# A change to a kernel

A Trainium2 kernel in raw Bass. Each change is traced through the code before it is run; then its result is given, and at the end why.

## The inputs

From the reference program:

~~~python
kernel_name = 'mk_adaln_attn_ffn_d1_seqx_r8_ee9bc7'
~~~

The reference program's inputs, by name, type and shape:

~~~text
x: float32 [8, 128, 512]
condB_codebook: float32 [8]
itok_B_0_7: int32 [8]
L0_cond_weight: float32 [512, 512]
L0_cond_scale_log: float32 [512, 4, 1]
L0_cond_lora_A: float32 [64, 512]
L0_cond_lora_B: float32 [512, 64]
L0_attn_Wqkv: float32 [512, 384]
L0_attn_bqkv: float32 [384]
L0_attn_Wo: float32 [128, 512]
L0_attn_bo: float32 [512]
L0_cond2_W: float32 [512, 512]
L0_cond2_Wr: float32 [8, 512]
L0_cond2_A: float32 [8, 16, 512]
L0_cond2_B: float32 [8, 512, 16]
L0_ffn_qweight: int32 [512, 512]
L0_ffn_scale: float32 []
L0_ffn_zero_point: float32 []
L0_ffn_bias: float32 [512]
~~~

## The kernel

This version passes the check below.

~~~python
from contextlib import ExitStack
import concourse.bass as bass
from concourse import mybir
F32 = mybir.dt.float32
F32R = mybir.dt.float32r
I32 = mybir.dt.int32
U32 = mybir.dt.uint32
ALU = mybir.AluOpType
ACT = mybir.ActivationFunctionType
AX = mybir.AxisListType
P = 128
def block_kernel(nc, small_in, lora_in, hl_t, x_t, cond_w, q_t, moe_w, wo_t, exp_b, wqkv, ffn_bias, lang, out):
    BATCH, SEQ, C = out.shape
    CT = C // P
    HALVES = 2
    TPH = BATCH // HALVES
    HT = TPH * SEQ
    PAIRS = BATCH // 2
    PT = 2 * SEQ
    D = wo_t.shape[2]
    RANK = P // 2
    E, R = 8, 16
    ER = E * R
    HL = hl_t.shape[2]
    LEVELS = 8
    CUTS = LEVELS - 1
    GROUPS = CT * CT
    SOFTMAX_SCALE = float(D) ** -0.5
    LORA_SCALE = 32.0 / 64.0
    CUT_GAIN = 2.0 ** 40
    LANG_BIAS = 5.0
    EXPERT_SCALE = 32.0 / 16.0
    CODEBOOK_FLOOR = 1e-8
    WARM_UP = 13
    FILL = 3
    X_LOADS = ("x0", "x0", "x1", "x1", "x2", "x2", "x2", "x2")
    HL_PARTS = ((0, 1), (2, 3), (4,), (5, 6, 7))
    assert SEQ == P and D == P and ER == P and HL == ER + E and HT == 512 and C == 512
    assert x_t.shape == (PAIRS, P, CT, PT)
    with ExitStack() as ctx:
        def sb(name, shape, dt=F32):
            return ctx.enter_context(nc.sbuf_tensor(name, shape, dt))
        def sem(name):
            return ctx.enter_context(nc.semaphore(name))
        SMALL = small_in.shape[1]
        small = sb("small", [P, SMALL])
        cb, ffn_scal = small[:, 0:LEVELS], small[:, LEVELS:LEVELS + 1]
        zero_point = small[:, LEVELS + 1:LEVELS + 2]
        qkv_bias, bo_col = small[:, LEVELS + 2:LEVELS + 5], small[:, LEVELS + 5:LEVELS + 5 + CT]
        scale = small[:, SMALL - GROUPS:SMALL]
        inv_scale = sb("inv_scale", [P, GROUPS])
        ffn_bias_bc = sb("ffn_bias_bc", [P, C])
        lang_i = sb("lang_i", [P, BATCH], I32)
        cb_tmp = sb("cb_tmp", [P, 4])
        levels = sb("levels", [P, LEVELS])
        cuts = sb("cuts", [P, CUTS])
        cut_bias = sb("cut_bias", [P, CUTS])
        ident = sb("ident", [P, P])
        ident_r = sb("ident_r", [P, P], F32R)
        lora = sb("lora", [P, 2, C])
        hlT = sb("hlT", [P, CT, HL])
        xT = sb("xT", [P, PAIRS, CT, PT])
        xT_hi = sb("xT_hi", [P, CT, BATCH * SEQ], F32R)
        xT_lo = sb("xT_lo", [P, CT, BATCH * SEQ], F32R)
        cond_n = sb("cond_n", [P, CT, C])
        q_i = sb("q_i", [P, CT, C], I32)
        moe = sb("moe", [P, CT, C])
        wqkv_n = sb("wqkv_n", [P, CT, 3 * D])
        split_a_hi = sb("split_a_hi", [P, CT, C], F32R)
        split_a_lo = sb("split_a_lo", [P, CT, C], F32R)
        split_b_hi = sb("split_b_hi", [P, CT, C], F32R)
        split_b_lo = sb("split_b_lo", [P, CT, C], F32R)
        G_hi = sb("G_hi", [P, CT, C], F32R)
        G_lo = sb("G_lo", [P, CT, C], F32R)
        wqkv_hi = sb("wqkv_hi", [P, CT, 3 * D], F32R)
        wqkv_lo = sb("wqkv_lo", [P, CT, 3 * D], F32R)
        expb = sb("expb", [P, CT, ER])
        expb_hi = sb("expb_hi", [P, CT, ER], F32R)
        expb_lo = sb("expb_lo", [P, CT, ER], F32R)
        woT = sb("woT", [P, CT, D])
        def as_tiles(ap):
            return ap.rearrange("p (t n) -> p t n", t=CT)
        woT_hi = as_tiles(sb("woT_hi", [P, C], F32R)[:, :])
        woT_lo = as_tiles(sb("woT_lo", [P, C], F32R)[:, :])
        ones = sb("ones", [P, P])
        ones_r = sb("ones_r", [P, P], F32R)
        bo_G = sb("bo_G", [P, C])
        bo_G_hi = sb("bo_G_hi", [P, C], F32R)
        bo_G_lo = sb("bo_G_lo", [P, C], F32R)
        bo_HL = sb("bo_HL", [P, HL])
        Bf_hi = sb("Bf_hi", [P, C], F32R)
        Bf_lo = sb("Bf_lo", [P, C], F32R)
        woG_hi = expb_hi[:, :, :].rearrange("p t n -> p (t n)")
        woG_lo = expb_lo[:, :, :].rearrange("p t n -> p (t n)")
        woHL = sb("woHL", [D, HL])
        boG = sb("boG", [P, C])
        y_bias = ffn_bias_bc
        hl_bias = sb("hl_bias", [P, HL])
        delta = sb("delta", [P, CT, C])
        cond_work = sb("cond_work", [P, 2, CT, C])
        level = cond_work[:, 0, :, :]
        beyond = [cond_work[:, 1, 2 * n:2 * n + 2, :].rearrange("p t n -> p (t n)") for n in range(2)]
        beyond.append(lora[:, :, :].rearrange("p a n -> p (a n)"))
        w_ffn = q_i[:, :, :].bitcast(F32)
        def place(ap, n):
            return ap[:, 2 * n:2 * n + 2, :]
        qT, kT = place(cond_n, 0), place(cond_n, 1)
        vT, v = place(delta, 0), place(delta, 1)
        probs, probsT = place(moe, 0), place(moe, 1)
        oT, gh = place(q_i, 0).bitcast(F32), place(q_i, 1).bitcast(F32)
        oT_hi, ghT_hi = place(split_a_hi, 0), place(split_a_hi, 1)
        oT_lo, ghT_lo = place(split_a_lo, 0), place(split_a_lo, 1)
        neg_max = sb("neg_max", [P, BATCH])
        row_sum = sb("row_sum", [P, BATCH])
        hl = sb("hl", [P, BATCH, HL])
        lang_f = sb("lang_f", [P, BATCH])
        lang_hot = sb("lang_hot", [P, BATCH, E])
        expert_no = sb("expert_no", [P, E])
        top = sb("top", [P, BATCH, 8])
        top_at = sb("top_at", [P, BATCH, 8], U32)
        top_exp = sb("top_exp", [P, BATCH])
        weight = sb("weight", [P, BATCH])
        gate = sb("gate", [P, BATCH, E])
        gate2 = sb("gate2", [P, BATCH, E])
        y_out = cond_work[:, :, :, :].rearrange("p a t c -> p (a t) c")
        EARLY = 7
        psum = [ctx.enter_context(nc.psum_tensor(f"psum{b}", [P, 512], F32)) for b in range(8)]
        LOADS = (["small", "lora_b", "lora_a", "hlT", "x0", "x1", "x2", "woT", "exp_b", "wqkv", "ffn_bias", "lang"]
                 + [f"{n}{o}" for n in ("q", "moe") for o in range(CT)] + ["cond_w0", "cond_w1"])
        loaded = {n: sem(f"ld_{n}") for n in LOADS}
        delta_done = sem("delta_done")
        G_done = sem("G_done")
        Bf_done = sem("Bf_done")
        woG_done = sem("woG_done")
        woHL_done = sem("woHL_done")
        boG_done = sem("boG_done")
        boHL_done = sem("boHL_done")
        xhl_done = sem("xhl_done")
        M_done = sem("M_done")
        qkvT_done = sem("qkvT_done")
        v_done = sem("v_done")
        scores_done = sem("scores_done")
        probsT_done = sem("probsT_done")
        oT_done = sem("oT_done")
        hl_done = sem("hl_done")
        ghT_done = sem("ghT_done")
        y_done = sem("y_done")
        moe_hi_ready = sem("moe_hi_ready")
        w_hi_ready = sem("w_hi_ready")
        expb_hi_ready = sem("expb_hi_ready")
        scale_ready = sem("scale_ready")
        level_set = sem("level_set")
        delta_ready = sem("delta_ready")
        beyond_ready = sem("beyond_ready")
        Bf_hi_ready = sem("Bf_hi_ready")
        woG_hi_ready = sem("woG_hi_ready")
        woT_hi_ready = sem("woT_hi_ready")
        xT_hi_ready = sem("xT_hi_ready")
        G_hi_ready = sem("G_hi_ready")
        hl_raw_ready = sem("hl_raw_ready")
        woHL_ready = sem("woHL_ready")
        boG_ready = sem("boG_ready")
        hl_bias_ready = sem("hl_bias_ready")
        wqkv_hi_ready = sem("wqkv_hi_ready")
        w_eff_hi_ready = sem("w_eff_hi_ready")
        M_hi_ready = sem("M_hi_ready")
        qkvT_ready = sem("qkvT_ready")
        v_ready = sem("v_ready")
        exp_ready = sem("exp_ready")
        probsT_ready = sem("probsT_ready")
        oT_ready = sem("oT_ready")
        oT_hi_ready = sem("oT_hi_ready")
        top_exp_ready = sem("top_exp_ready")
        ghT_hi_ready = sem("ghT_hi_ready")
        dve_step = sem("dve_step")
        levels_ready = sem("levels_ready")
        picks_ready = sem("picks_ready")
        cut_bias_ready = sem("cut_bias_ready")
        w_ready = sem("w_ready")
        w_lo_ready = sem("w_lo_ready")
        ident_r_ready = sem("ident_r_ready")
        norm_first_ready = sem("norm_first_ready")
        picked = sem("picked")
        G_lo_ready = sem("G_lo_ready")
        Bf_lo_ready = sem("Bf_lo_ready")
        woG_lo_ready = sem("woG_lo_ready")
        lang_hot_ready = sem("lang_hot_ready")
        inv_scale_ready = sem("inv_scale_ready")
        wd_ready = sem("wd_ready")
        w_eff_ready = sem("w_eff_ready")
        w_eff_lo_ready = sem("w_eff_lo_ready")
        bo_G_ready = sem("bo_G_ready")
        bo_HL_ready = sem("bo_HL_ready")
        M_lo_ready = sem("M_lo_ready")
        max_ready = sem("max_ready")
        probs_ready = sem("probs_ready")
        oT_lo_ready = sem("oT_lo_ready")
        logits_ready = sem("logits_ready")
        hl_read = sem("hl_read")
        top_diff_ready = sem("top_diff_ready")
        gh_ready = sem("gh_ready")
        ghT_lo_ready = sem("ghT_lo_ready")
        y_ready = sem("y_ready")
        pool_step = sem("pool_step")
        ident_ready = sem("ident_ready")
        ones_ready = sem("ones_ready")
        y_bias_ready = sem("y_bias_ready")
        wd_late_ready = sem("wd_late_ready")
        norm_late_ready = sem("norm_late_ready")
        level_late_set = sem("level_late_set")
        moe_lo_ready = sem("moe_lo_ready")
        expb_lo_ready = sem("expb_lo_ready")
        xT_lo_ready = sem("xT_lo_ready")
        woT_lo_ready = sem("woT_lo_ready")
        wqkv_ready = sem("wqkv_ready")
        hl_x_ready = sem("hl_x_ready")
        stored = sem("stored")
        block = ctx.enter_context(nc.Block())
        @block.sync
        def _(sp):
            def load(name, dst, src):
                sp.dma_start(dst, src).then_inc(loaded[name], 16)
            def load_proj_weights(o):
                load(f"q{o}", q_i[:, o, :], q_t[:, o, :])
                load(f"moe{o}", moe[:, o, :], moe_w[:, o, :])
            load("lora_b", lora[0:RANK, 0, :], lora_in[0:RANK, 0, :])
            load("small", small[:, :], small_in)
            load("cond_w0", cond_n[:, 0:2, :], cond_w[:, 0:2, :])
            load("hlT", hlT[:, :, :], hl_t)
            load("x0", xT[:, 0, :, :], x_t[0])
            load_proj_weights(0)
            load_proj_weights(1)
            load("cond_w1", cond_n[:, 2:4, :], cond_w[:, 2:4, :])
            load_proj_weights(2)
            load_proj_weights(3)
            load("x1", xT[:, 1, :, :], x_t[1])
            load("woT", woT[:, :, :], wo_t)
            load("exp_b", expb[:, :, :], exp_b)
            load("wqkv", wqkv_n[:, :, :], wqkv)
            load("x2", xT[:, 2:4, :, :].rearrange("p h t n -> p h (t n)"), x_t[2:4].rearrange("h p t n -> p h (t n)"))
            load("ffn_bias", ffn_bias_bc[:, :], ffn_bias.partition_broadcast(P))
            load("lang", lang_i[:, :], lang.partition_broadcast(P))
            for b in range(BATCH - 1):
                sp.wait_ge(y_ready, b + 1)
                sp.dma_start(out[b], y_out[:, b, :]).then_inc(stored, 16)
            b = BATCH - 1
            for n in range(2):
                sp.wait_ge(y_ready, b + n + 1)
                s = slice(n * C // 2, (n + 1) * C // 2)
                sp.dma_start(out[b, :, s], y_out[:, b, s]).then_inc(stored, 16)
            sp.wait_ge(stored, 16 * (BATCH + 1))
        def g_block(ap, g):
            return ap[:, g // CT, (g % CT) * P:(g % CT + 1) * P]
        def x_pair(pair):
            return slice(pair * PT, (pair + 1) * PT)
        def half(ap, h):
            return ap[:, 2 * h:2 * h + 2, :].rearrange("p t n -> p (t n)")
        def blocks(h):
            return cond_n[:, 2 * h:2 * h + 2, :].rearrange("p t (g n) -> p (t g) n", n=P)
        def nth(j, h):
            return CUTS * h + j
        @block.scalar
        def _(act):
            def rounded(hi, full, ready):
                act.activation(hi, full, ACT.Copy).then_inc(ready, 1)
            act.dma_start(lora[0:RANK, 1, :], lora_in[0:RANK, 1, :]).then_inc(loaded["lora_a"], 16)
            act.wait_ge(loaded["small"], 16)
            act.activation(scale, scale, ACT.Exp).then_inc(scale_ready, 1)
            def moe_hi(o):
                act.wait_ge(loaded[f"moe{o}"], 16)
                rounded(split_a_hi[:, o, :], moe[:, o, :], moe_hi_ready)
            def w_hi(o):
                act.wait_ge(w_ready, o + 1)
                rounded(split_b_hi[:, o, :], w_ffn[:, o, :], w_hi_ready)
            def set_level():
                act.wait_ge(ones_ready, 1)
                act.wait_ge(levels_ready, 1)
                act.activation(half(level, 0), ones[:, 0:1].to_broadcast([P, 2 * C]), ACT.Identity,
                               bias=levels[:, 0:1], scale=0.0).then_inc(level_set, 1)
            def beyond_cut(j, h):
                n = nth(j, h)
                if (j, h) == (0, 0):
                    act.wait_ge(norm_first_ready, 1)
                    act.wait_ge(cut_bias_ready, 1)
                elif j == 0:
                    act.wait_ge(norm_late_ready, 1)
                if n >= len(beyond):
                    act.wait_ge(picked, n - len(beyond) + 1)
                act.activation(beyond[n % len(beyond)], half(cond_n, h), ACT.Relu, bias=cut_bias[:, j:j + 1], scale=CUT_GAIN)\
                   .then_inc(beyond_ready, 1)
            def x_hi(pair):
                act.wait_ge(loaded[X_LOADS[2 * pair]], 16)
                act.wait_ge(loaded[X_LOADS[2 * pair + 1]], 16)
                rounded(xT_hi[:, :, x_pair(pair)], xT[:, pair, :, :], xT_hi_ready)
            def hl_raw(part, bank, at=0):
                ts = HL_PARTS[part]
                act.wait_ge(xhl_done, part + 1)
                act.activation(hl[:, ts[0]:ts[-1] + 1, :],
                               psum[bank][:, at:at + len(ts) * HL].rearrange("p (t n) -> p t n", t=len(ts)),
                               ACT.Copy).then_inc(hl_raw_ready, 1)
            def delta_out(o):
                act.wait_ge(delta_done, o + 1)
                act.activation(delta[:, o, :], psum[o][:, :], ACT.Copy, scale=LORA_SCALE).then_inc(delta_ready, 1)
            def w_eff_hi(o):
                act.wait_ge(w_eff_ready, o + 1)
                rounded(split_a_hi[:, o, :], level[:, o, :], w_eff_hi_ready)
            def wqkv_round(o):
                act.wait_ge(loaded["wqkv"], 16)
                rounded(wqkv_hi[:, o, :], wqkv_n[:, o, :], wqkv_hi_ready)
            delta_out(0)
            delta_out(1)
            set_level()
            delta_out(2)
            delta_out(3)
            beyond_cut(0, 0)
            beyond_cut(1, 0)
            moe_hi(1)
            w_hi(1)
            beyond_cut(2, 0)
            hl_raw(0, 4)
            moe_hi(2)
            w_hi(2)
            beyond_cut(3, 0)
            moe_hi(3)
            w_hi(3)
            beyond_cut(4, 0)
            x_hi(0)
            beyond_cut(5, 0)
            act.wait_ge(loaded["exp_b"], 16)
            rounded(expb_hi[:, 1:CT, :], expb[:, 1:CT, :], expb_hi_ready)
            beyond_cut(6, 0)
            for i in range(CT):
                act.wait_ge(G_done, i + 1)
                rounded(G_hi[:, i, :], psum[i][:, :], G_hi_ready)
            beyond_cut(0, 1)
            hl_raw(1, 5)
            beyond_cut(1, 1)
            act.wait_ge(woHL_done, 1)
            act.wait_ge(xhl_done, 3)
            act.activation(woHL[:, :], psum[6][:, 0:HL], ACT.Copy).then_inc(woHL_ready, 1)
            hl_raw(2, 6, HL)
            beyond_cut(2, 1)
            x_hi(1)
            act.wait_ge(Bf_done, 1)
            act.activation(Bf_hi[:, :], psum[4][:, :], ACT.Copy, scale=EXPERT_SCALE).then_inc(Bf_hi_ready, 1)
            wqkv_round(0)
            w_eff_hi(0)
            w_eff_hi(1)
            beyond_cut(3, 1)
            wqkv_round(1)
            beyond_cut(4, 1)
            wqkv_round(2)
            wqkv_round(3)
            beyond_cut(5, 1)
            beyond_cut(6, 1)
            act.wait_ge(loaded["woT"], 16)
            rounded(woT_hi, woT[:, :, :], woT_hi_ready)
            w_eff_hi(2)
            w_eff_hi(3)
            x_hi(2)
            x_hi(3)
            for i in range(CT):
                act.wait_ge(M_done, i + 1)
                act.activation(split_b_hi[:, i, 0:3 * D], psum[i][:, 0:3 * D], ACT.Copy).then_inc(M_hi_ready, 1)
            def qkv_out(h, which, bank, n):
                act.wait_ge(qkvT_done, n)
                if which == 2:
                    act.activation(vT[:, h, :], psum[bank][:, :], ACT.Copy).then_inc(qkvT_ready, 1)
                else:
                    act.activation((qT, kT)[which][:, h, :], psum[bank][:, :], ACT.Identity,
                                   bias=qkv_bias[:, which:which + 1]).then_inc(qkvT_ready, 1)
            def v_out(h, bank):
                act.wait_ge(v_done, h + 1)
                act.activation(v[:, h, :], psum[bank][:, :], ACT.Copy).then_inc(v_ready, 1)
            def exps(h, bank):
                act.wait_ge(max_ready, h + 1)
                for b in range(TPH):
                    n = TPH * h + b
                    act.activation(probs[:, h, b * P:(b + 1) * P], psum[bank][:, b * P:(b + 1) * P], ACT.Exp,
                                   bias=neg_max[:, n:n + 1], scale=SOFTMAX_SCALE,
                                   accum_out=row_sum[:, n:n + 1]).then_inc(exp_ready, 1)
            def probsT_out(h, bank):
                act.wait_ge(probsT_done, h + 1)
                act.activation(probsT[:, h, :], psum[bank][:, :], ACT.Copy).then_inc(probsT_ready, 1)
            def oT_out(h, bank):
                act.wait_ge(oT_done, h + 1)
                act.activation(oT[:, h, :], psum[bank][:, :], ACT.Identity, bias=qkv_bias[:, 2:3])\
                   .then_inc(oT_ready, 1)
                act.wait_ge(oT_ready, h + 1)
                act.activation(oT_hi[:, h, :], oT[:, h, :], ACT.Copy).then_inc(oT_hi_ready, 1)
            def top_exps(h):
                act.wait_ge(top_diff_ready, h + 1)
                act.activation(top_exp[:, TPH * h:TPH * (h + 1)], top_exp[:, TPH * h:TPH * (h + 1)], ACT.Exp)\
                   .then_inc(top_exp_ready, 1)
            def ghT_out(h, bank):
                act.wait_ge(ghT_done, h + 1)
                act.activation(ghT_hi[:, h, :], psum[bank][:, :], ACT.Copy).then_inc(ghT_hi_ready, 1)
            qkv_out(0, 0, 0, 1)
            qkv_out(0, 1, 1, 2)
            act.wait_ge(woG_done, 1)
            rounded(woG_hi, psum[3][:, :], woG_hi_ready)
            qkv_out(0, 2, 2, 3)
            act.wait_ge(boHL_done, 1)
            act.activation(hl_bias[:, :], psum[1][:, 0:HL], ACT.Copy).then_inc(hl_bias_ready, 1)
            exps(0, 3)
            qkv_out(1, 2, 0, 4)
            v_out(0, 2)
            act.wait_ge(boG_done, 1)
            act.activation(boG[:, :], psum[1][:, :], ACT.Copy).then_inc(boG_ready, 1)
            probsT_out(0, 3)
            qkv_out(1, 1, 2, 5)
            oT_out(0, 0)
            qkv_out(1, 0, 3, 6)
            top_exps(0)
            ghT_out(0, 1)
            exps(1, 0)
            v_out(1, 2)
            hl_raw(3, 3)
            probsT_out(1, 0)
            oT_out(1, 1)
            top_exps(1)
            ghT_out(1, 0)
        @block.gpsimd
        def _(pool):
            steps = [0]
            def alone(ins):
                steps[0] += 1
                ins.then_inc(pool_step, 1)
                pool.wait_ge(pool_step, steps[0])
            def rest(lo, full, hi, ready):
                pool.tensor_tensor(lo, full, hi, ALU.subtract).then_inc(ready, 1)
            alone(pool.memset(ident[:, :], 0.0))
            pool.affine_select(out=ident[:, :], in_=ident[:, :], compare_op=ALU.not_equal, fill=1.0,
                               base=0, pattern=[[-1, P]], channel_multiplier=1).then_inc(ident_ready, 1)
            pool.memset(ones[:, :], 1.0).then_inc(ones_ready, 1)
            for e in range(E):
                pool.memset(expert_no[:, e:e + 1], float(e)).then_inc(ident_ready, 1)
            def x_lo(pair):
                pool.wait_ge(xT_hi_ready, pair + 1)
                rest(xT_lo[:, :, x_pair(pair)], xT[:, pair, :, :], xT_hi[:, :, x_pair(pair)], xT_lo_ready)
            def wqkv_rest(o):
                pool.wait_ge(wqkv_hi_ready, o + 1)
                rest(wqkv_lo[:, o, :], wqkv_n[:, o, :], wqkv_hi[:, o, :], wqkv_ready)
            def moe_rest(o):
                pool.wait_ge(moe_hi_ready, o)
                rest(split_a_lo[:, o, :], moe[:, o, :], split_a_hi[:, o, :], moe_lo_ready)
            moe_rest(1)
            moe_rest(2)
            pool.wait_ge(picked, 3)
            moe_rest(3)
            pool.wait_ge(w_lo_ready, 3)
            pool.wait_ge(loaded["cond_w1"], 16)
            pool.wait_ge(delta_ready, CT)
            pool.tensor_tensor(cond_n[:, 2:4, :], cond_n[:, 2:4, :], delta[:, 2:4, :], ALU.add).then_inc(wd_late_ready, 1)
            pool.wait_ge(wd_late_ready, 1)
            pool.wait_ge(inv_scale_ready, 1)
            pool.tensor_tensor(blocks(1), blocks(1), inv_scale[:, GROUPS // 2:GROUPS].unsqueeze(2).to_broadcast(
                [P, GROUPS // 2, P]), ALU.mult).then_inc(norm_late_ready, 1)
            pool.tensor_copy(half(level, 1), levels[:, 0:1].to_broadcast([P, 2 * C])).then_inc(level_late_set, 1)
            pool.wait_ge(expb_hi_ready, 1)
            rest(expb_lo[:, 1:CT, :], expb[:, 1:CT, :], expb_hi[:, 1:CT, :], expb_lo_ready)
            x_lo(0)
            pool.wait_ge(w_eff_ready, 2)
            x_lo(1)
            wqkv_rest(0)
            pool.wait_ge(w_eff_lo_ready, 2)
            wqkv_rest(1)
            wqkv_rest(2)
            wqkv_rest(3)
            pool.wait_ge(w_eff_lo_ready, CT)
            pool.wait_ge(woT_hi_ready, 1)
            rest(woT_lo, woT[:, :, :], woT_hi, woT_lo_ready)
            x_lo(2)
            x_lo(3)
            def hl_x(part):
                ts = HL_PARTS[part]
                t = slice(ts[0], ts[-1] + 1)
                pool.wait_ge(hl_raw_ready, part + 1)
                pool.wait_ge(hl_bias_ready, 1)
                alone(pool.tensor_tensor(hl[:, t, :], hl[:, t, :],
                                         hl_bias[:, :].unsqueeze(1).to_broadcast([P, len(ts), HL]), ALU.add))
                pool.wait_ge(lang_hot_ready, 1)
                pool.tensor_tensor(hl[:, t, ER:HL], hl[:, t, ER:HL], lang_hot[:, t, :], ALU.add)\
                    .then_inc(hl_x_ready, 1)
            hl_x(0)
            hl_x(1)
            hl_x(2)
            pool.wait_ge(boG_ready, 1)
            pool.wait_ge(loaded["ffn_bias"], 16)
            pool.tensor_tensor(y_bias[:, :], boG[:, :], ffn_bias_bc[:, :], ALU.add).then_inc(y_bias_ready, 1)
            hl_x(3)
        @block.vector
        def _(dve):
            steps = [0]
            def mark(ins):
                steps[0] += 1
                ins.then_inc(dve_step, 1)
                return steps[0]
            def alone(ins):
                dve.wait_ge(dve_step, mark(ins))
            dve.wait_ge(loaded["small"], 16)
            mark(dve.tensor_reduce(cb_tmp[:, 0:1], cb, AX.X, ALU.max))
            alone(dve.tensor_reduce(cb_tmp[:, 1:2], cb, AX.X, ALU.min))
            alone(dve.tensor_scalar(cb_tmp[:, 1:2], cb_tmp[:, 1:2], -1.0, CODEBOOK_FLOOR, ALU.mult, ALU.max))
            alone(dve.tensor_tensor(cb_tmp[:, 2:3], cb_tmp[:, 0:1], cb_tmp[:, 1:2], ALU.max))
            alone(dve.reciprocal(cb_tmp[:, 3:4], cb_tmp[:, 2:3]))
            dve.tensor_scalar(levels[:, :], cb, cb_tmp[:, 3:4], None, ALU.mult).then_inc(levels_ready, 1)
            dve.tensor_scalar(psum[EARLY][:, 0:LEVELS], cb, cb_tmp[:, 3:4], None, ALU.mult).then_inc(picks_ready, 1)
            dve.wait_ge(levels_ready, 1)
            alone(dve.tensor_tensor(cuts[:, :], levels[:, 1:LEVELS], levels[:, 0:CUTS], ALU.add))
            cuts_at = mark(dve.tensor_scalar(cuts[:, :], cuts[:, :], 0.5, None, ALU.mult))
            dve.wait_ge(scale_ready, 1)
            dve.reciprocal(inv_scale[:, :], scale).then_inc(inv_scale_ready, 1)
            def bo_hl():
                dve.wait_ge(loaded["hlT"], 16)
                at = mark(dve.tensor_scalar(bo_HL[:, :], hlT[:, 0, :], bo_col[:, 0:1], None, ALU.mult))
                for c in range(1, CT):
                    dve.wait_ge(dve_step, at)
                    ins = dve.scalar_tensor_tensor(bo_HL[:, :], hlT[:, c, :], bo_col[:, c:c + 1], bo_HL[:, :],
                                                   ALU.mult, ALU.add)
                    if c == CT - 1:
                        ins.then_inc(bo_HL_ready, 1)
                    else:
                        at = mark(ins)
            def keep(j, op, k):
                return mark(dve.tensor_tensor(cuts[:, j:j + 1], cuts[:, j:j + 1], cuts[:, k:k + 1], op))
            def w_full(o):
                dve.wait_ge(loaded[f"q{o}"], 16)
                dve.tensor_scalar(w_ffn[:, o, :], q_i[:, o, :], zero_point, ffn_scal, ALU.subtract, ALU.mult)\
                   .then_inc(w_ready, 1)
            def w_lo(o):
                dve.wait_ge(w_hi_ready, o)
                dve.tensor_tensor(split_b_lo[:, o, :], w_ffn[:, o, :], split_b_hi[:, o, :], ALU.subtract)\
                   .then_inc(w_lo_ready, 1)
            def w_delta_first():
                dve.wait_ge(loaded["cond_w0"], 16)
                dve.wait_ge(delta_ready, 2)
                dve.tensor_tensor(cond_n[:, 0:2, :], cond_n[:, 0:2, :], delta[:, 0:2, :], ALU.add).then_inc(wd_ready, 1)
            def pick(j, h):
                n = nth(j, h)
                dve.wait_ge(beyond_ready, n + 1)
                if n == 0:
                    dve.wait_ge(picks_ready, 1)
                    dve.wait_ge(level_set, 1)
                elif j == 0:
                    dve.wait_ge(level_late_set, 1)
                else:
                    dve.wait_ge(picked, n)
                dve.copy_predicated(half(level, h), beyond[n % len(beyond)].bitcast(I32),
                                    psum[EARLY][:, j + 1:j + 2].to_broadcast([P, 2 * C])).then_inc(picked, 1)
            def w_eff(o):
                dve.wait_ge(picked, nth(CUTS - 1, o // 2) + 1)
                for g in range(CT * o, CT * (o + 1)):
                    ins = dve.scalar_tensor_tensor(g_block(level, g), g_block(level, g), scale[:, g:g + 1],
                                                   g_block(delta, g), ALU.mult, ALU.add)
                ins.then_inc(w_eff_ready, 1)
            def w_eff_lo(o):
                dve.wait_ge(w_eff_hi_ready, o + 1)
                dve.tensor_tensor(split_a_lo[:, o, :], level[:, o, :], split_a_hi[:, o, :], ALU.subtract)\
                   .then_inc(w_eff_lo_ready, 1)
            def G_rest(i):
                dve.wait_ge(G_hi_ready, i + 1)
                dve.tensor_tensor(G_lo[:, i, :], psum[i][:, :], G_hi[:, i, :], ALU.subtract).then_inc(G_lo_ready, 1)
            dve.wait_ge(dve_step, cuts_at)
            keep(1, ALU.min, 3)
            keep(5, ALU.max, 3)
            kept = keep(4, ALU.max, 3)
            dve.wait_ge(ident_ready, 1)
            dve.tensor_copy(ident_r[:, :], ident[:, :]).then_inc(ident_r_ready, 1)
            dve.wait_ge(dve_step, kept)
            keep(0, ALU.min, 1)
            keep(2, ALU.max, 1)
            keep(4, ALU.min, 5)
            kept = keep(6, ALU.max, 5)
            dve.wait_ge(dve_step, kept)
            alone(dve.tensor_tensor(cuts[:, 2:3], cuts[:, 2:3], cuts[:, 3:4], ALU.min))
            dve.tensor_scalar(cut_bias[:, :], cuts[:, :], -CUT_GAIN, None, ALU.mult).then_inc(cut_bias_ready, 1)
            w_delta_first()
            dve.wait_ge(wd_ready, 1)
            dve.wait_ge(inv_scale_ready, 1)
            dve.tensor_tensor(blocks(0), blocks(0), inv_scale[:, 0:GROUPS // 2].unsqueeze(2).to_broadcast(
                [P, GROUPS // 2, P]), ALU.mult).then_inc(norm_first_ready, 1)
            w_full(0)
            pick(0, 0)
            w_full(1)
            pick(1, 0)
            w_lo(1)
            w_full(2)
            pick(2, 0)
            w_lo(2)
            w_full(3)
            pick(3, 0)
            w_lo(3)
            pick(4, 0)
            pick(5, 0)
            pick(6, 0)
            for i in range(CT):
                G_rest(i)
            pick(0, 1)
            pick(1, 1)
            w_eff(0)
            w_eff(1)
            dve.wait_ge(Bf_hi_ready, 1)
            dve.scalar_tensor_tensor(Bf_lo[:, :], psum[4][:, :], EXPERT_SCALE, Bf_hi[:, :], ALU.mult, ALU.subtract)\
               .then_inc(Bf_lo_ready, 1)
            pick(2, 1)
            pick(3, 1)
            w_eff_lo(0)
            w_eff_lo(1)
            pick(4, 1)
            pick(5, 1)
            pick(6, 1)
            w_eff(2)
            w_eff(3)
            w_eff_lo(2)
            w_eff_lo(3)
            for i in range(CT):
                dve.wait_ge(M_hi_ready, i + 1)
                dve.tensor_tensor(split_b_lo[:, i, 0:3 * D], psum[i][:, 0:3 * D], split_b_hi[:, i, 0:3 * D],
                                  ALU.subtract).then_inc(M_lo_ready, 1)
            dve.wait_ge(loaded["lang"], 16)
            alone(dve.tensor_copy(lang_f[:, :], lang_i[:, :]))
            dve.wait_ge(ident_ready, 1 + E)
            alone(dve.tensor_tensor(lang_hot[:, :, :], lang_f[:, :].unsqueeze(2).to_broadcast([P, BATCH, E]),
                                    expert_no[:, :].unsqueeze(1).to_broadcast([P, BATCH, E]), ALU.is_equal))
            dve.tensor_scalar(lang_hot[:, :, :], lang_hot[:, :, :], LANG_BIAS, None, ALU.mult).then_inc(lang_hot_ready, 1)
            bo_hl()
            dve.wait_ge(G_lo_ready, CT)
            parts = [part[:, c, :].bitcast(F32) for c in range(CT) for part in (G_hi, G_lo)]
            one = mark(dve.tensor_scalar(bo_G[:, :], parts[0], bo_col[:, 0:1], None, ALU.mult))
            for n in range(1, 2 * CT):
                dve.wait_ge(dve_step, one)
                one = mark(dve.scalar_tensor_tensor(bo_G[:, :], parts[n], bo_col[:, n // 2:n // 2 + 1], bo_G[:, :],
                                                    ALU.mult, ALU.add))
            dve.wait_ge(ones_ready, 1)
            mark(dve.tensor_copy(ones_r[:, :], ones[:, :]))
            dve.wait_ge(dve_step, one)
            dve.tensor_copy(bo_G_hi[:, :], bo_G[:, :]).then_inc(bo_G_ready, 1)
            dve.wait_ge(bo_G_ready, 1)
            dve.tensor_tensor(bo_G_lo[:, :], bo_G[:, :], bo_G_hi[:, :], ALU.subtract).then_inc(bo_G_ready, 1)
            dve.wait_ge(woG_hi_ready, 1)
            dve.tensor_tensor(woG_lo, psum[3][:, :], woG_hi, ALU.subtract).then_inc(woG_lo_ready, 1)
            def softmax_max(h, bank):
                dve.wait_ge(scores_done, h + 1)
                m = neg_max[:, TPH * h:TPH * (h + 1)]
                alone(dve.tensor_reduce(m, psum[bank][:, :].rearrange("p (b k) -> p b k", b=TPH), AX.X, ALU.max))
                dve.tensor_scalar(m, m, -SOFTMAX_SCALE, None, ALU.mult).then_inc(max_ready, 1)
            def softmax_norm(h):
                dve.wait_ge(exp_ready, TPH * (h + 1))
                s = row_sum[:, TPH * h:TPH * (h + 1)]
                alone(dve.reciprocal(s, s))
                pr = probs[:, h, :].rearrange("p (b k) -> p b k", b=TPH)
                dve.tensor_tensor(pr, pr, s.unsqueeze(2).to_broadcast([P, TPH, P]), ALU.mult).then_inc(probs_ready, 1)
            def o_lo(h):
                dve.wait_ge(oT_hi_ready, h + 1)
                dve.tensor_tensor(oT_lo[:, h, :], oT[:, h, :], oT_hi[:, h, :], ALU.subtract).then_inc(oT_lo_ready, 1)
            def gating(h, banks):
                t0 = TPH * h
                T = slice(t0, t0 + TPH)
                def add_o(pair, cols):
                    p = hl[:, t0 + 2 * pair:t0 + 2 * pair + 2, cols]
                    o = psum[banks[pair]][:, 0:2 * HL].rearrange("p (t n) -> p t n", t=2)[:, :, cols]
                    return dve.tensor_tensor(p, o, p, ALU.add)
                for pair in range(2):
                    dve.wait_ge(hl_done, 2 * h + pair + 1)
                    dve.wait_ge(hl_x_ready, pair + 1 if h == 0 else len(HL_PARTS))
                    add_o(pair, slice(ER, HL)).then_inc(logits_ready, 1)
                for t in range(t0, t0 + TPH):
                    dve.wait_ge(logits_ready, 2 * h + (t - t0) // 2 + 1)
                    last = mark(dve.max(top[:, t, :], hl[:, t, ER:HL]))
                dve.wait_ge(dve_step, last)
                dve.tensor_tensor(top_exp[:, T], top[:, T, 1], top[:, T, 0], ALU.subtract).then_inc(top_diff_ready, 1)
                for t in range(t0, t0 + TPH):
                    last = mark(dve.max_index(top_at[:, t, :], top[:, t, :], hl[:, t, ER:HL]))
                add_o(0, slice(0, ER)).then_inc(hl_read, 1)
                dve.wait_ge(dve_step, last)
                nos = expert_no[:, :].unsqueeze(1).to_broadcast([P, TPH, E])
                def over_experts(ap):
                    return ap.unsqueeze(2).to_broadcast([P, TPH, E])
                mark(dve.tensor_tensor(gate[:, T, :], nos, over_experts(top_at[:, T, 0]), ALU.is_equal))
                hot = mark(dve.tensor_tensor(gate2[:, T, :], nos, over_experts(top_at[:, T, 1]), ALU.is_equal))
                add_o(1, slice(0, ER)).then_inc(hl_read, 1)
                dve.wait_ge(top_exp_ready, h + 1)
                dve.wait_ge(dve_step, hot)
                one = mark(dve.tensor_tensor(gate2[:, T, :], gate2[:, T, :], over_experts(top_exp[:, T]), ALU.mult))
                both = mark(dve.tensor_scalar(weight[:, T], top_exp[:, T], 1.0, None, ALU.add))
                dve.wait_ge(dve_step, one)
                mark(dve.tensor_tensor(gate[:, T, :], gate[:, T, :], gate2[:, T, :], ALU.add))
                dve.wait_ge(dve_step, both)
                alone(dve.reciprocal(weight[:, T], weight[:, T]))
                alone(dve.tensor_tensor(gate[:, T, :], gate[:, T, :], over_experts(weight[:, T]), ALU.mult))
                dve.wait_ge(hl_read, 2 * h + 2)
                dve.tensor_tensor(gh[:, h, :].rearrange("p (t e r) -> p t e r", t=TPH, e=E),
                                  hl[:, T, 0:ER].rearrange("p t (e r) -> p t e r", e=E),
                                  gate[:, T, :].unsqueeze(3).to_broadcast([P, TPH, E, R]), ALU.mult)\
                   .then_inc(gh_ready, 1)
            def gh_lo(h, bank):
                dve.wait_ge(ghT_hi_ready, h + 1)
                dve.tensor_tensor(ghT_lo[:, h, :], psum[bank][:, :], ghT_hi[:, h, :], ALU.subtract)\
                   .then_inc(ghT_lo_ready, 1)
            def y_store(t, n=slice(0, C)):
                dve.wait_ge(y_done, t + 1)
                dve.wait_ge(y_bias_ready, 1)
                dve.tensor_tensor(y_out[:, t, n], psum[4 + t % 4][:, n], y_bias[:, n], ALU.add).then_inc(y_ready, 1)
            softmax_max(0, 3)
            softmax_norm(0)
            o_lo(0)
            gating(0, (1, 2))
            softmax_max(1, 0)
            gh_lo(0, 1)
            softmax_norm(1)
            for t in range(TPH):
                y_store(t)
            o_lo(1)
            gating(1, (2, 3))
            gh_lo(1, 0)
            for t in range(TPH, BATCH - 1):
                y_store(t)
            for n in range(2):
                y_store(BATCH - 1, slice(n * C // 2, (n + 1) * C // 2))
        @block.tensor
        def _(pe):
            def three(out_ap, l_hi, l_lo, r_hi, r_lo, first, last):
                pe.matmul(out_ap, l_hi, r_hi, start=first, stop=False)
                pe.matmul(out_ap, l_hi, r_lo, start=False, stop=False)
                return pe.matmul(out_ap, l_lo, r_hi, start=False, stop=last)
            pe.wait_ge(ident_ready, 1)
            def idle_turns(n):
                for _ in range(n):
                    pe.transpose(psum[6][:, 0:P], ident[:, :], ident[:, :])
            idle_turns(WARM_UP)
            pe.wait_ge(loaded["lora_b"], 16)
            pe.wait_ge(loaded["lora_a"], 16)
            for o in range(CT):
                pe.matmul(psum[o][:, :], lora[0:RANK, 0, o * P:(o + 1) * P], lora[0:RANK, 1, :], start=True, stop=True)\
                  .then_inc(delta_done, 1)
            idle_turns(FILL)
            def x_hl(part, bank, batches=None, base=0):
                for t in (batches or HL_PARTS[part]):
                    pe.wait_ge(loaded[X_LOADS[t]], 16)
                    at, s = base + (t - HL_PARTS[part][0]) * HL, slice(t % 2 * SEQ, (t % 2 + 1) * SEQ)
                    for c in range(CT):
                        mm = pe.matmul(psum[bank][:, at:at + HL], xT[:, t // 2, c, s], hlT[:, c, :],
                                       start=(c == 0), stop=(c == CT - 1))
                if t == HL_PARTS[part][-1]:
                    mm.then_inc(xhl_done, 1)
            def G_first():
                pe.wait_ge(w_ready, 1)
                pe.wait_ge(loaded["moe0"], 16)
                for i in range(CT):
                    pe.wait_ge(delta_ready, i + 1)
                    pe.matmul(psum[i][:, :], moe[:, 0, i * P:(i + 1) * P], w_ffn[:, 0, :], start=True, stop=False)
            def G_product(o):
                pe.wait_ge(moe_hi_ready, o)
                pe.wait_ge(w_hi_ready, o)
                for i in range(CT):
                    pe.matmul(psum[i][:, :], split_a_hi[:, o, i * P:(i + 1) * P], split_b_hi[:, o, :],
                              start=False, stop=False)
                pe.wait_ge(w_lo_ready, o)
                for i in range(CT):
                    pe.matmul(psum[i][:, :], split_a_hi[:, o, i * P:(i + 1) * P], split_b_lo[:, o, :],
                              start=False, stop=False)
                pe.wait_ge(moe_lo_ready, o)
                for i in range(CT):
                    s = slice(i * P, (i + 1) * P)
                    pe.matmul(psum[i][:, :], split_a_lo[:, o, s], split_b_hi[:, o, :], start=False, stop=False)
                    if o == CT - 1:
                        pe.matmul(psum[i][:, s], ident_r[:, :], ident_r[:, :], start=False, stop=True)\
                          .then_inc(G_done, 1)
            pe.wait_ge(loaded["hlT"], 16)
            x_hl(0, 4)
            G_first()
            G_product(1)
            G_product(2)
            pe.wait_ge(ident_r_ready, 1)
            G_product(3)
            x_hl(1, 5)
            pe.wait_ge(loaded["woT"], 16)
            for c in range(CT):
                mm = pe.matmul(psum[6][:, 0:HL], woT[:, c, :], hlT[:, c, :], start=(c == 0), stop=(c == CT - 1))
            mm.then_inc(woHL_done, 1)
            x_hl(2, 6, base=HL)
            pe.wait_ge(loaded["exp_b"], 16)
            pe.wait_ge(hl_raw_ready, 1)
            pe.matmul(psum[4][:, :], expb[:, 0, :], w_ffn[:, 0, :], start=True, stop=False)
            pe.wait_ge(expb_lo_ready, 1)
            for o in range(1, CT):
                mm = three(psum[4][:, :], expb_hi[:, o, :], expb_lo[:, o, :], split_b_hi[:, o, :],
                           split_b_lo[:, o, :], False, o == CT - 1)
            mm.then_inc(Bf_done, 1)
            def y_x(t, channels=range(CT)):
                for c in channels:
                    s = slice(t * SEQ, (t + 1) * SEQ)
                    three(psum[4 + t % 4][:, :], xT_hi[:, c, s], xT_lo[:, c, s], G_hi[:, c, :], G_lo[:, c, :],
                          c == 0, False)
            def y_o(t):
                h, s = t // TPH, slice((t % TPH) * SEQ, (t % TPH + 1) * SEQ)
                three(psum[4 + t % 4][:, :], oT_hi[:, h, s], oT_lo[:, h, s], woG_hi, woG_lo, False, False)
            def y_gh(t):
                h, s = t // TPH, slice((t % TPH) * SEQ, (t % TPH + 1) * SEQ)
                three(psum[4 + t % 4][:, :], ghT_hi[:, h, s], ghT_lo[:, h, s], Bf_hi[:, :], Bf_lo[:, :], False, True)\
                    .then_inc(y_done, 1)
            def M_part(o, i):
                return three(psum[i][:, 0:3 * D], split_a_hi[:, o, i * P:(i + 1) * P], split_a_lo[:, o, i * P:(i + 1) * P],
                             wqkv_hi[:, o, :], wqkv_lo[:, o, :], o == 0, o == CT - 1)
            def wo_G(bank):
                pe.wait_ge(woT_lo_ready, 1)
                for c in range(CT):
                    mm = three(psum[bank][:, :], woT_hi[:, c, :], woT_lo[:, c, :], G_hi[:, c, :], G_lo[:, c, :],
                               c == 0, c == CT - 1)
                mm.then_inc(woG_done, 1)
            pe.wait_ge(G_lo_ready, CT)
            pe.wait_ge(xT_lo_ready, 1)
            pe.wait_ge(hl_raw_ready, 2)
            y_x(1)
            pe.wait_ge(Bf_lo_ready, 1)
            y_x(0)
            pe.wait_ge(woHL_ready, 1)
            pe.wait_ge(hl_raw_ready, 3)
            pe.wait_ge(xT_lo_ready, 2)
            y_x(2)
            for o in range(2):
                pe.wait_ge(wqkv_ready, o + 1)
                pe.wait_ge(w_eff_lo_ready, o + 1)
                for i in range(CT):
                    M_part(o, i)
            pe.wait_ge(picked, HALVES * CUTS)
            y_x(3)
            pe.wait_ge(wqkv_ready, CT)
            for i in range(CT):
                for o in range(2, CT):
                    pe.wait_ge(w_eff_lo_ready, o + 1)
                    mm = M_part(o, i)
                mm.then_inc(M_done, 1)
            def qkv(h, which, bank):
                for i in range(CT):
                    if (h, which) == (0, 0):
                        pe.wait_ge(M_lo_ready, i + 1)
                    m = slice(which * D, (which + 1) * D)
                    s = slice(h * HT, (h + 1) * HT)
                    mm = three(psum[bank][:, :], split_b_hi[:, i, m], split_b_lo[:, i, m], xT_hi[:, i, s],
                               xT_lo[:, i, s], i == 0, i == CT - 1)
                mm.then_inc(qkvT_done, 1)
            def v_rows(h, bank):
                for b in range(TPH):
                    mm = pe.transpose(psum[bank][:, b * P:(b + 1) * P], vT[:, h, b * P:(b + 1) * P], ident[:, :])
                mm.then_inc(v_done, 1)
            def scores(h, bank):
                for b in range(TPH):
                    s = slice(b * P, (b + 1) * P)
                    mm = pe.matmul(psum[bank][:, s], qT[:, h, s], kT[:, h, s], start=True, stop=True)
                mm.then_inc(scores_done, 1)
            def probs_turn(h, bank):
                pe.wait_ge(probs_ready, h + 1)
                for b in range(TPH):
                    s = slice(b * P, (b + 1) * P)
                    mm = pe.transpose(psum[bank][:, s], probs[:, h, s], ident[:, :])
                mm.then_inc(probsT_done, 1)
            def attend(h, bank):
                pe.wait_ge(probsT_ready, h + 1)
                pe.wait_ge(v_ready, h + 1)
                for b in range(TPH):
                    s = slice(b * P, (b + 1) * P)
                    mm = pe.matmul(psum[bank][:, s], v[:, h, s], probsT[:, h, s], start=True, stop=True)
                mm.then_inc(oT_done, 1)
            def o_hl(h, pair, bank):
                for t in range(2):
                    s = slice((2 * pair + t) * P, (2 * pair + t + 1) * P)
                    mm = pe.matmul(psum[bank][:, t * HL:(t + 1) * HL], oT[:, h, s], woHL[:, :], start=True, stop=True)
                mm.then_inc(hl_done, 1)
            def gh_turn(h, bank):
                pe.wait_ge(gh_ready, h + 1)
                for b in range(TPH):
                    s = slice(b * P, (b + 1) * P)
                    mm = pe.transpose(psum[bank][:, s], gh[:, h, s], ident[:, :])
                mm.then_inc(ghT_done, 1)
            qkv(0, 0, 0)
            qkv(0, 1, 1)
            wo_G(3)
            qkv(0, 2, 2)
            pe.wait_ge(qkvT_ready, 2)
            pe.wait_ge(woG_lo_ready, 1)
            scores(0, 3)
            pe.wait_ge(ones_ready, 1)
            pe.wait_ge(bo_HL_ready, 1)
            pe.matmul(psum[1][:, 0:HL], ones[:, :], bo_HL[:, :], start=True, stop=True).then_inc(boHL_done, 1)
            pe.wait_ge(xT_lo_ready, PAIRS)
            qkv(1, 2, 0)
            pe.wait_ge(qkvT_ready, 3)
            v_rows(0, 2)
            pe.wait_ge(hl_bias_ready, 1)
            pe.wait_ge(bo_G_ready, 2)
            pe.matmul(psum[1][:, :], ones_r[:, :], bo_G_hi[:, :], start=True, stop=False)
            pe.matmul(psum[1][:, :], ones_r[:, :], bo_G_lo[:, :], start=False, stop=True).then_inc(boG_done, 1)
            probs_turn(0, 3)
            pe.wait_ge(v_ready, 1)
            qkv(1, 1, 2)
            pe.wait_ge(qkvT_ready, 4)
            attend(0, 0)
            qkv(1, 0, 3)
            pe.wait_ge(oT_ready, 1)
            pe.wait_ge(woHL_ready, 1)
            pe.wait_ge(boG_ready, 1)
            o_hl(0, 0, 1)
            pe.wait_ge(qkvT_ready, 5)
            o_hl(0, 1, 2)
            pe.wait_ge(oT_hi_ready, 1)
            pe.wait_ge(oT_lo_ready, 1)
            y_o(0)
            pe.wait_ge(qkvT_ready, 6)
            scores(1, 0)
            for t in range(1, TPH):
                y_o(t)
            x_hl(3, 3, (5,))
            gh_turn(0, 1)
            x_hl(3, 3, (6, 7))
            v_rows(1, 2)
            pe.wait_ge(ghT_hi_ready, 1)
            pe.wait_ge(ghT_lo_ready, 1)
            for t in range(TPH):
                y_gh(t)
            probs_turn(1, 0)
            pe.wait_ge(y_ready, 1)
            y_x(4)
            attend(1, 1)
            pe.wait_ge(y_ready, 2)
            y_x(5)
            pe.wait_ge(oT_ready, 2)
            o_hl(1, 0, 2)
            pe.wait_ge(hl_raw_ready, 4)
            o_hl(1, 1, 3)
            pe.wait_ge(oT_hi_ready, 2)
            pe.wait_ge(oT_lo_ready, 2)
            y_o(4)
            y_o(5)
            pe.wait_ge(y_ready, 3)
            y_x(6)
            y_o(6)
            gh_turn(1, 0)
            pe.wait_ge(y_ready, 4)
            y_x(7, range(0, CT - 1))
            pe.wait_ge(ghT_hi_ready, 2)
            pe.wait_ge(ghT_lo_ready, 2)
            for t in range(TPH, BATCH - 1):
                y_gh(t)
            y_x(7, range(CT - 1, CT))
            y_o(7)
            y_gh(7)
_INPUTS = ["small", "lora", "hl_t", "x_t", "cond_w", "q_t", "moe_w", "wo_t", "exp_b", "wqkv", "ffn_bias", "lang"]
def layouts(i):
    import numpy as np
    a = {n: np.asarray(v) for n, v in i.items()}
    def tiles(m):
        return m.reshape(-1, P, m.shape[-1]).transpose(1, 0, 2)
    def all_rows(v):
        return np.broadcast_to(v.reshape(1, -1), (P, v.size))
    def columns(v):
        return v.reshape(-1, P).T
    x = a["x"]
    n_exp, rank, ch = a["L0_cond2_A"].shape
    pairs = x.shape[0] // 2
    lora_bt, lora_a = a["L0_cond_lora_B"].T, a["L0_cond_lora_A"]
    laid = {
        "small": np.concatenate([all_rows(a["condB_codebook"]), all_rows(a["L0_ffn_scale"]),
                                 all_rows(a["L0_ffn_zero_point"]), columns(a["L0_attn_bqkv"]),
                                 columns(a["L0_attn_bo"]),
                                 tiles(a["L0_cond_scale_log"].reshape(ch, -1)).reshape(P, -1)], axis=1),
        "lora": np.stack([np.concatenate([lora_bt, lora_bt]), np.concatenate([lora_a, lora_a])], axis=1),
        "hl_t": tiles(np.concatenate([a["L0_cond2_A"].reshape(n_exp * rank, ch), a["L0_cond2_Wr"]]).T),
        "x_t": x.reshape(pairs, 2 * x.shape[1], ch // P, P).transpose(0, 3, 2, 1),
        "cond_w": tiles(a["L0_cond_weight"]),
        "q_t": tiles(a["L0_ffn_qweight"].T),
        "moe_w": tiles(a["L0_cond2_W"]),
        "wo_t": tiles(a["L0_attn_Wo"].T),
        "exp_b": tiles(a["L0_cond2_B"].transpose(1, 0, 2).reshape(ch, n_exp * rank)),
        "wqkv": tiles(a["L0_attn_Wqkv"]),
        "ffn_bias": a["L0_ffn_bias"],
        "lang": a["itok_B_0_7"],
    }
    return {n: np.ascontiguousarray(laid[n]) for n in _INPUTS}
def kernel(**inputs):
    import concourse.bacc as bacc
    from concourse.bass_utils import run_bass_kernel_spmd
    nc = bacc.Bacc("TRN2", target_bir_lowering=False, num_devices=1)
    arrays = layouts(inputs)
    args = [nc.dram_tensor("in_" + n, a.shape, mybir.dt.from_np(a.dtype), kind="ExternalInput").ap()
            for n, a in arrays.items()]
    out = nc.dram_tensor("out", inputs["x"].shape, F32, kind="ExternalOutput").ap()
    block_kernel(nc, *args, out)
    result = run_bass_kernel_spmd(nc, [{"in_" + n: a for n, a in arrays.items()}], core_ids=[0])
    return result.results[0]["out"]
~~~

## The check

Each version is built for the chip and then run in the instruction-level simulator with its race detector on. The run must end, and the outputs must be finite and agree with the reference within bounds. A version can fail by a data race, a semaphore race, a deadlock, NaN or inf, wrong values, a read of memory that it has not written, or a refusal by the build. The simulator fills memory that was never written with NaN and refuses most reads of bytes that still belong to an earlier tile. The race detector takes semaphore waits and drains, with what follows from them, as order. Queue order serves between TensorE's matmuls and transposes, except in the row-tile case below; on another engine it does not order a compute instruction's write after an earlier compute instruction's read, whatever the distance. It also counts as data races, when nothing orders them, two engines on one PSUM bank and 32-partition quadrant, reads included; two matmuls from different row tiles of one tiling mode into one bank and quadrant; and two Pool instructions in which different Q7 cores both read or both write the same 16 partitions, the cores being counted from each operand's start partition. A wait on an engine's compute instruction covers its earlier compute instructions. Most reads of SBUF or PSUM bytes last written under another tensor's name are refused, padding included.

## Change 1, to the kernel above

~~~diff
--- before.py
+++ after.py
@@ -31,8 +31,8 @@
     LANG_BIAS = 5.0
     EXPERT_SCALE = 32.0 / 16.0
     CODEBOOK_FLOOR = 1e-8
-    WARM_UP = 13
-    FILL = 3
+    WARM_UP = 7
+    FILL = 4
     X_LOADS = ("x0", "x0", "x1", "x1", "x2", "x2", "x2", "x2")
     HL_PARTS = ((0, 1), (2, 3), (4,), (5, 6, 7))
     assert SEQ == P and D == P and ER == P and HL == ER + E and HT == 512 and C == 512
@@ -57,6 +57,7 @@
         cut_bias = sb("cut_bias", [P, CUTS])
         ident = sb("ident", [P, P])
         ident_r = sb("ident_r", [P, P], F32R)
+        blank = sb("blank", [P, P])
         lora = sb("lora", [P, 2, C])
         hlT = sb("hlT", [P, CT, HL])
         xT = sb("xT", [P, PAIRS, CT, PT])
@@ -172,6 +173,7 @@
         oT_hi_ready = sem("oT_hi_ready")
         top_exp_ready = sem("top_exp_ready")
         ghT_hi_ready = sem("ghT_hi_ready")
+        blank_ready = sem("blank_ready")
         dve_step = sem("dve_step")
         levels_ready = sem("levels_ready")
         picks_ready = sem("picks_ready")
@@ -204,6 +206,7 @@
         pool_step = sem("pool_step")
         ident_ready = sem("ident_ready")
         ones_ready = sem("ones_ready")
+        lora_rows_ready = sem("lora_rows_ready")
         y_bias_ready = sem("y_bias_ready")
         wd_late_ready = sem("wd_late_ready")
         norm_late_ready = sem("norm_late_ready")
@@ -498,6 +501,8 @@
                 return steps[0]
             def alone(ins):
                 dve.wait_ge(dve_step, mark(ins))
+            dve.memset(blank[:, :], 0.0).then_inc(blank_ready, 1)
+            dve.memset(lora[RANK:P, :, :], 0.0).then_inc(lora_rows_ready, 1)
             dve.wait_ge(loaded["small"], 16)
             mark(dve.tensor_reduce(cb_tmp[:, 0:1], cb, AX.X, ALU.max))
             alone(dve.tensor_reduce(cb_tmp[:, 1:2], cb, AX.X, ALU.min))
@@ -724,15 +729,16 @@
                 pe.matmul(out_ap, l_hi, r_hi, start=first, stop=False)
                 pe.matmul(out_ap, l_hi, r_lo, start=False, stop=False)
                 return pe.matmul(out_ap, l_lo, r_hi, start=False, stop=last)
-            pe.wait_ge(ident_ready, 1)
+            pe.wait_ge(blank_ready, 1)
             def idle_turns(n):
                 for _ in range(n):
-                    pe.transpose(psum[6][:, 0:P], ident[:, :], ident[:, :])
+                    pe.matmul(psum[6][:, 0:P], blank[:, :], blank[:, :], start=True, stop=True)
             idle_turns(WARM_UP)
             pe.wait_ge(loaded["lora_b"], 16)
             pe.wait_ge(loaded["lora_a"], 16)
+            pe.wait_ge(lora_rows_ready, 1)
             for o in range(CT):
-                pe.matmul(psum[o][:, :], lora[0:RANK, 0, o * P:(o + 1) * P], lora[0:RANK, 1, :], start=True, stop=True)\
+                pe.matmul(psum[o][:, :], lora[:, 0, o * P:(o + 1) * P], lora[:, 1, :], start=True, stop=True)\
                   .then_inc(delta_done, 1)
             idle_turns(FILL)
             def x_hl(part, bank, batches=None, base=0):
@@ -841,6 +847,7 @@
                     mm = three(psum[bank][:, :], split_b_hi[:, i, m], split_b_lo[:, i, m], xT_hi[:, i, s],
                                xT_lo[:, i, s], i == 0, i == CT - 1)
                 mm.then_inc(qkvT_done, 1)
+            pe.wait_ge(ident_ready, 1)
             def v_rows(h, bank):
                 for b in range(TPH):
                     mm = pe.transpose(psum[bank][:, b * P:(b + 1) * P], vT[:, h, b * P:(b + 1) * P], ident[:, :])
~~~

### Trace

1. The diff, hunk by hunk.
- `WARM_UP` 13 to 7, `FILL` 3 to 4: counts of idle PE instructions into `psum[6][:, 0:P]`.
- New SBUF tensor `blank`, [128, 128] F32.
- New semaphore `blank_ready`.
- New semaphore `lora_rows_ready`.
- DVE: two memsets at the head of its stream, on `blank[:, :]` and on `lora[RANK:P, :, :]` (partitions 64..127).
- PE: the first wait becomes `blank_ready >= 1` in place of `ident_ready >= 1`; idle turns become matmuls of `blank`; a wait on `lora_rows_ready`; the delta matmuls contract 128 rows of `lora` in place of 64.
- PE: `pe.wait_ge(ident_ready, 1)` is placed before `def v_rows`.

2. Space. `blank` adds 128 × 4 = 512 bytes a partition. The kernel is large, so the old total matters. In KiB a partition:
- x: `xT`, `xT_hi`, `xT_lo` 3 × 16 = 48.
- 8 KiB tensors: `cond_n`, `q_i`, `moe`, four `split_*`, `G_hi`, `G_lo`, `delta`: 10 × 8 = 80.
- `wqkv_n`, `wqkv_hi`, `wqkv_lo`: 3 × 6 = 18. `cond_work` 16. `lora` 4.
- 2 KiB tensors: `ffn_bias_bc`, three `expb*`, three `woT*`, three `bo_G*`, two `Bf_*`, `boG`: 13 × 2 = 26.
- Sum so far: 192 KiB = 196,608 bytes.
- In bytes: `hlT` 2176, `hl` 4352, `ident`, `ident_r`, `ones`, `ones_r` 2048, `bo_HL`, `woHL`, `hl_bias` 1632: 10,208.
- Small ones: `small` (8+1+1+3+4+16 = 33 columns) 132, `inv_scale` 64, `lang_i` 32, `cb_tmp` 16, `levels` 32, `cuts` 28, `cut_bias` 28, `neg_max`, `row_sum`, `lang_f`, `expert_no`, `top_exp`, `weight` 192, `lang_hot`, `top`, `top_at`, `gate`, `gate2` 1280: 1,804.
- Total 208,620, with `blank` 209,132. The Trainium skill's page "SBUF — State Buffer" gives about 208 KiB usable after the descriptor scratch. About 3,700 bytes remain for alignment padding, whose size is not printed. The sum fits.

3. Semaphores. Two more are added to roughly 110. The chip has 256 a core. Each new one gets one increment by 1 and one wait for 1, so no other increment can meet the wait.

4. `blank`. The only writer is `dve.memset(blank[:, :], 0.0).then_inc(blank_ready, 1)`. The only reader is PE, after `pe.wait_ge(blank_ready, 1)`. The memset has no wait in front of it, so no cycle can form. Both matmul operands are F32 in SBUF with 128 partitions, and the output is 128 fp32 columns in one bank.

5. The `lora` memset. Does it overlap the loads? SP writes `lora[0:RANK, 0, :]` and ACT's DMA writes `lora[0:RANK, 1, :]`, both on partitions 0..63. The memset covers partitions 64..127, starts on a quadrant boundary, and spans 2 × 512 floats. The bytes are disjoint and written under the name `lora`. Its DVE neighbours are the `blank` memset and the reduce into `cb_tmp`, neither of which touches `lora`.

6. The delta matmuls, o = 0..3. The stationary operand is `lora[:, 0, o*128:(o+1)*128]`, columns 0..127 at o = 0, 256..383 at o = 2, 384..511 at o = 3. The moving operand is `lora[:, 1, :]`, [128, 512]. Rows 0..63 are covered by the waits on `loaded["lora_b"]` and `loaded["lora_a"]` at 16, rows 64..127 by `lora_rows_ready`. The extra rows add 0 × 0, so the product equals the old 64-row product. The duplicated rows of `lora_in` are never loaded, so nothing is counted twice.

7. `lora` is reused as `beyond[2]`. Can ACT's write over all 128 partitions meet the memset or the wider PE read? The first use is `beyond_cut(2, 0)`, n = 2, slot 2 % 3 = 2. Earlier in ACT's stream, `delta_out(3)` does `act.wait_ge(delta_done, 4)`. The fourth increment sits on the last delta matmul, which came after `pe.wait_ge(lora_rows_ready, 1)`. So memset, PE reads and ACT write are chained by semaphore waits.

8. Idle turns into bank 6. Seven matmuls run before the delta matmuls and four after, each with `start=True, stop=True`. Who else touches `psum[6]`? The next PE group is the `woT`/`hlT` product, whose c = 0 matmul has `start=True`, clears the bits of the bank and overwrites columns 0..135. The Trainium skill's page "PSUM — Partial Sum Buffer" states that matmuls start and complete in program order. ACT reads bank 6 only after `woHL_done >= 1` and `xhl_done >= 3`. `x_hl(2, 6, base=HL)` starts its own group at column 136, after the first group has finished. The zeros left by the idle turns are overwritten before any read. During warm-up, DVE writes only `psum[EARLY]`, bank 7, and ACT's `delta_out` reads banks 0..3. During warm-up bank 6 is not shared across engines. All these matmuls now use the full 128 rows, so the row-tile rule has nothing to match.

9. The removed wait on `ident_ready`. What did PE read under it? `ident` is read by the transposes in `v_rows`, `probs_turn` and `gh_turn`. The new wait sits in the body of the PE block, after the `M_done` loop and before `qkv(0, 0, 0)`, hence before `v_rows(0, 2)`, the first transpose. `ident_r` is read in `G_product(3)` behind `pe.wait_ge(ident_r_ready, 1)`, which DVE raises after its own `dve.wait_ge(ident_ready, 1)`. `ones` has `pe.wait_ge(ones_ready, 1)`. PE reads no other early Pool output.

10. Is the later wait ambiguous? `ident_ready` gets 1 from `affine_select`, then 8 from the `expert_no` memsets, reaching 9. All come from Pool's one stream, and the first carries the `affine_select`. By the time PE reaches the wait it has already passed `ident_r_ready`, which follows DVE's wait for the same value 1, so that increment is ordered before it through a chain. Under the check's rule a wait on an engine's compute instruction covers its earlier compute instructions, so any later increment would also cover the `ident` write. No clear occurs.

11. Deadlock. The new PE waits depend on two unconditional DVE instructions and on Pool's second instruction, which follows only `alone(pool.memset(ident...))`. DVE's `steps` counter is untouched because the memsets do not use `mark`, so all `dve_step` values stay as they were.

12. Weighing. No step reached a fault. The riskiest new access is the 128-row read of `lora` by the delta matmuls; `pe.wait_ge(lora_rows_ready, 1)` orders it after the zeroing, and `act.wait_ge(delta_done, o + 1)` at o = 3 orders the later overwrite. The remaining doubt is SBUF padding against a margin near 3.7 KB. The version is expected to build, run to the end and agree with the reference.

Verdict before the run: it passes the check (chance of passing: 90 in 100).

### Result

The version passed the check. It also gave the right result on a Trainium2 chip.

## Why change 1 passed

A near version failed with a data race:

~~~text
RaceCondition: Serialization hazard (Pool instruction with Q7 core 4 writing SBUF partitions 64-79 then Pool instruction with Q7 core 0 writing SBUF partitions 64-79): the earlier instruction is Pool instruction #8 and engine Pool is only synchronized with Pool instructions through #5 when the current instruction issues; two Q7 cores both reading, or both writing, the same 16 SBUF partitions at the same time can corrupt data and hang the Pool engine (seen on trn2 hardware). Make the Pool engine wait for the earlier instruction's completion before it issues the current one.
Earlier instruction:
[cut]
~~~

From that version to this one:

~~~diff
--- before.py
+++ after.py
@@ -32,5 +32,5 @@
     EXPERT_SCALE = 32.0 / 16.0
     CODEBOOK_FLOOR = 1e-8
-    WARM_UP = 15
+    WARM_UP = 7
     FILL = 4
     X_LOADS = ("x0", "x0", "x1", "x1", "x2", "x2", "x2", "x2")
@@ -437,5 +437,4 @@
                                base=0, pattern=[[-1, P]], channel_multiplier=1).then_inc(ident_ready, 1)
             pool.memset(ones[:, :], 1.0).then_inc(ones_ready, 1)
-            pool.memset(lora[RANK:P, :, :], 0.0).then_inc(lora_rows_ready, 1)
             for e in range(E):
                 pool.memset(expert_no[:, e:e + 1], float(e)).then_inc(ident_ready, 1)
@@ -504,4 +503,5 @@
                 dve.wait_ge(dve_step, mark(ins))
             dve.memset(blank[:, :], 0.0).then_inc(blank_ready, 1)
+            dve.memset(lora[RANK:P, :, :], 0.0).then_inc(lora_rows_ready, 1)
             dve.wait_ge(loaded["small"], 16)
             mark(dve.tensor_reduce(cb_tmp[:, 0:1], cb, AX.X, ALU.max))
@@ -733,5 +733,5 @@
             def idle_turns(n):
                 for _ in range(n):
-                    pe.transpose(psum[6][:, 0:P], blank[:, :], blank[:, :])
+                    pe.matmul(psum[6][:, 0:P], blank[:, :], blank[:, :], start=True, stop=True)
             idle_turns(WARM_UP)
             pe.wait_ge(loaded["lora_b"], 16)
~~~

The exposed place is the zeroing of `lora[RANK:P, :, :]`, an operand starting at partition 64. The passing version issues it as `dve.memset(lora[RANK:P, :, :], 0.0).then_inc(lora_rows_ready, 1)`, and `pe.wait_ge(lora_rows_ready, 1)` orders the 128-row delta matmuls after it.

The near version issued it on Pool, right after `pool.memset(ones[:, :], 1.0)`, with no Pool wait between. The deciding rule comes from the message and the check: two different Q7 cores may not write the same 16 partitions without a wait, cores being counted from the operand's start partition. The `lora` memset starts at 64, so core 0 takes partitions 64-79, while a write starting at 0 gives them to core 4. The earlier instruction #8 is likely the `ones` memset or the `affine_select`; "through #5" likely reaches the `ident` memset, which the wait in `alone` covers.

The unwaited `ones` and `expert_no` memsets also stand in the passing kernel. Both start at partition 0, so each group of 16 partitions keeps one core.

The near version on a chip: not run.

The trace in hindsight. Steps 5 to 7 decided it: the memset covers partitions 64..127, disjoint from the loads, `pe.wait_ge(lora_rows_ready, 1)` orders the read, and `delta_done` at 4 orders the overwrite through `beyond[2]`. The recount gives 209,132 bytes, a margin of about 3,700 under about 212,800, and 109 semaphores before the change. Step 2 left alignment padding open, since it is not printed; the successful build settles that doubt. The trace did not remark that placing the memset on DVE keeps it outside the Q7 core rule.

To carry over. When a change adds a write that starts at a partition other than 0, check which engine issues it. On Pool, compare its start partition with those of the earlier Pool writes not yet waited for, since the check counts Q7 cores from each operand's start and wants a wait or an explicit drain where different cores write the same 16 partitions.
